# A change to a kernel

A Trainium2 kernel in Tile for eight cores. Each change is traced through the code before it is run; then its result is given, and at the end why.

## The inputs

From the reference program:

~~~python
kernel_name = 'mk_adaln_attn_ffn_d1_seqx_r8_fb44ea'
~~~

The reference program's inputs, by name, type and shape, before any split over the cores:

~~~text
x: bfloat16 [64, 32, 512]
cond_128: bfloat16 [64, 128]
fside_S_0: bfloat16 [32]
L0_cond_W0: bfloat16 [128, 128]
L0_cond_b0: bfloat16 [128]
L0_cond_W1: bfloat16 [128, 128]
L0_cond_b1: bfloat16 [128]
L0_cond_W2: bfloat16 [128, 8]
L0_cond_b2: bfloat16 [8]
L0_cond_weight: bfloat16 [8, 32, 32, 1]
L0_cond_bias_k: bfloat16 [8, 32]
L0_attn_Wq: bfloat16 [512, 512]
L0_attn_Wkv: bfloat16 [512, 32]
L0_attn_Wo: bfloat16 [512, 512]
L0_cond2_weight: bfloat16 [32, 8, 9]
L0_cond2_c_weight: bfloat16 [32, 128]
L0_ffn_W_org: bfloat16 [512, 512]
L0_ffn_lora_down: bfloat16 [8, 512, 64]
L0_ffn_lora_up: bfloat16 [8, 64, 512]
L0_ffn_lora_keys: bfloat16 [8, 128]
L0_ffn_Wq: bfloat16 [128, 512]
~~~

## The kernel

This version passes the check below.

~~~python
import ml_dtypes
import numpy as np
import concourse.bass as bass
from concourse import mybir
from concourse.libnrt import PhysicalAddress, logical_to_physical_core_id
from concourse.replica_groups import get_dma_mask_from_physical
BF = mybir.dt.bfloat16
FP = mybir.dt.float32
HF = mybir.dt.float16
ACTF = mybir.ActivationFunctionType
ALU = mybir.AluOpType
AX = mybir.AxisListType
ET = mybir.EngineType
def input_shard_spec():
    return {
        "x": (("core_a", "core_b", "hbm"), None, None),
        "cond_128": (("core_a", "core_b", "hbm"), None),
    }
def _const_tables():
    p = np.arange(128)
    a = np.zeros((128, 270), np.float32)
    a[:, 0:128] = np.eye(128)
    a[:, 128:132] = (p[:, None] // 32) == np.arange(4)[None, :]
    a[:, 132:136] = 0.25 * (((p[:, None] // 16) % 4) == np.arange(4)[None, :])
    a[:, 136:140] = ((p[:, None] % 32) // 8) == np.arange(4)[None, :]
    a[:, 140:142] = ((p[:, None] // 32) % 2) == np.arange(2)[None, :]
    a[:, 142:270] = (p[:, None] % 32) == (p[None, :] % 32)
    sel = np.zeros((8, 256), np.float32)
    for t in range(2):
        sel[:, 128 * t:128 + 128 * t] = np.arange(8)[:, None] == (4 * t + p[None, :] // 32)
    slopes = np.array([(2.0 ** (-0.25)) ** (i + 1) for i in range(32)], np.float32)
    q = np.arange(32)
    rel = (q[None, :] - q[:, None]).astype(np.float32)
    bias = slopes[None, :, None] * rel[:, None, :]
    bias = np.where((q[None, :] <= q[:, None])[:, None, :], bias, -1e30)
    hi = bias.astype(ml_dtypes.bfloat16)
    lo = np.where(bias > -1e29, bias - hi.astype(np.float32), 0.0)
    b = np.zeros((128, 512), np.float32)
    for j in range(2):
        hs = [8 * n + 4 * j + i for n in (0, 2, 1, 3) for i in range(4)]
        b[64 * j:64 * j + 32] = hi.astype(np.float32)[:, hs].reshape(32, 512)
        b[64 * j + 32:64 * j + 64] = lo[:, hs].reshape(32, 512)
    def split3(z):
        r = []
        for _ in range(3):
            w = z.astype(ml_dtypes.bfloat16).astype(np.float32)
            r.append(w)
            z = z - w
        return np.stack(r)
    c = np.zeros((70, 1152), np.float32)
    for gq in range(8):
        h = 8 * (0, 2, 1, 3)[gq % 4] + 4 * (gq // 4) + p // 32
        k = p % 32
        sl = slice(128 * gq, 128 * gq + 128)
        c[0:16, sl] = np.arange(16)[:, None] == (4 * (gq % 4) + p // 32)[None, :]
        c[32:64, sl] = q[:, None] == k[None, :]
        c[64:67, sl] = split3((slopes[h] * k).astype(np.float32))
        c[67:70, sl] = split3(-slopes[h])
    c[32:64, 1024:] = np.where(q[:, None] > (p % 32)[None, :], -1e30, 0.0)
    c[64:67, 1024:] = 1.0
    c[67:70, 1024:] = (p % 32)[None, :]
    return tuple(z.astype(ml_dtypes.bfloat16) for z in (a, b, sel, c))
def kernel(tc, ins, outs):
    nc = tc.nc
    v, s, g, t_, y_ = nc.vector, nc.scalar, nc.gpsimd, nc.tensor, nc.sync
    out = outs[0]
    ta, tb, ts, tl = _const_tables()
    ca_d = nc.inline_tensor(ta, name="const_a")
    cs_d = nc.inline_tensor(ts, name="const_s")
    cb_d = nc.inline_tensor(tb, name="const_b")
    cl_d = nc.inline_tensor(tl, name="const_l")
    with (
        tc.tile_pool(name="sb", bufs=1) as sb,
        tc.tile_pool(name="psum", bufs=1, space=bass.MemoryType.PSUM) as pp,
    ):
        def sbt(name, shape, dt=BF):
            return sb.tile(shape, dt, name=name, tag=name)
        def ps(t, shape=(128, 512), dt=FP):
            return pp.tile(list(shape), dt, name=f"w{t}", tag=f"w{t}", bufs=2)
        def ps2(t):
            return pp.tile([128, 1024], FP, name=f"S{t}", tag=f"S{t}", bufs=1)
        def bc(ap, dim, n):
            a = ap.unsqueeze(dim)
            sh = list(a.shape)
            sh[dim] = n
            return a.broadcast_to(sh)
        recv = [sbt("recv0", [128, 8, 512])] + [sbt(f"recv1{k}", [128, 8, 256]) for k in range(2)]
        osb = [sbt("osb0", [128, 512])] + [sbt(f"osb1{k}", [128, 256]) for k in range(2)]
        condT, cond = sbt("condT", [128, 8]), sbt("cond", [8, 128])
        W0, W1b, W2b = sbt("W0", [128, 128]), sbt("W1b", [128, 128]), sbt("W2b", [128, 8])
        W1, W2 = sbt("W1", [128, 128], FP), sbt("W2", [128, 8], FP)
        b0, b1, b2 = sbt("b0", [1, 128]), sbt("b1", [1, 128]), sbt("b2", [1, 8])
        ca, cb, csel = sbt("ca", [128, 270]), sbt("cb", [128, 512]), sbt("csel", [8, 256])
        cl = sbt("cl", [70, 1152])
        p32 = sbt("p32", [32, 465])
        x = [sbt(f"x{t}", [128, 512]) for t in range(2)]
        Wq, Wkv, Wo = sbt("Wq", [128, 4, 512]), sbt("Wkv", [128, 4, 32]), sbt("Wo", [128, 4, 512])
        Worg, down, up = sbt("Worg", [128, 4, 512]), sbt("down", [128, 8, 4, 64]), sbt("up", [128, 4, 512])
        Wqf, keys = sbt("Wqf", [128, 512]), sbt("keys", [8, 128])
        ones = sbt("ones", [128, 128])
        xp = [sbt(f"xp{t}", [128, 520]) for t in range(2)]
        ysr = [sbt(f"ysr{t}", [128, 4, 4, 32]) for t in range(2)]
        xr = ins["x"].rearrange("(t b) s h -> t (b s) h", t=2)
        dum = sbt("dum", [128, 1], FP)
        v.memset(dum[:], 0.0)
        v.memset(ones[:], 1.0)
        s.activation(dum[:], dum[:], ACTF.Gelu)
        y_.dma_start(out=condT[:], in_=ins["cond_128"].rearrange("b d -> d b"))
        y_.dma_start(out=W0[:], in_=ins["L0_cond_W0"][:, :])
        y_.dma_start(out=b0[:], in_=ins["L0_cond_b0"][:].unsqueeze(0))
        y_.dma_start(out=W1b[:], in_=ins["L0_cond_W1"][:, :])
        y_.dma_start(out=b1[:], in_=ins["L0_cond_b1"][:].unsqueeze(0))
        g.dma_start(out=W2b[:], in_=ins["L0_cond_W2"][:, :])
        g.dma_start(out=b2[:], in_=ins["L0_cond_b2"][:].unsqueeze(0))
        g.dma_start(out=p32[:, 256:264], in_=ins["L0_cond_bias_k"].rearrange("k o -> o k"))
        y_.dma_start(out=p32[:, 0:256].rearrange("o (k i) -> o k i", k=8),
                     in_=ins["L0_cond_weight"].rearrange("k o i one -> o k (i one)"))
        y_.dma_start(out=ca[:], in_=ca_d[:, :])
        y_.dma_start(out=x[0][:], in_=xr[0])
        y_.dma_start(out=Wkv[:], in_=ins["L0_attn_Wkv"].rearrange("(c p) n -> p c n", p=128))
        y_.dma_start(out=x[1][:], in_=xr[1])
        y_.dma_start(out=cb[:], in_=cb_d[:, :])
        y_.dma_start(out=Wq[:], in_=ins["L0_attn_Wq"].rearrange("(c p) n -> p c n", p=128))
        g.dma_start(out=p32[:, 264:336], in_=ins["L0_cond2_weight"].rearrange("o i t -> o (i t)"))
        g.dma_start(out=p32[:, 336:464], in_=ins["L0_cond2_c_weight"][:, :])
        g.dma_start(out=p32[:, 464:465], in_=ins["fside_S_0"][:].unsqueeze(1))
        g.dma_start(out=cl[:], in_=cl_d[:, :])
        y_.dma_start(out=Worg[:], in_=ins["L0_ffn_W_org"].rearrange("(c p) n -> p c n", p=128))
        g.dma_start(out=cond[:], in_=ins["cond_128"][:, :])
        g.dma_start(out=csel[:], in_=cs_d[:, :])
        g.dma_start(out=keys[:], in_=ins["L0_ffn_lora_keys"][:, :])
        wor = ins["L0_attn_Wo"].rearrange("(n m e) o -> n e m o", n=2, m=4)
        for n in range(2):
            y_.dma_start(out=Wo[64 * n:64 * n + 64], in_=wor[n])
        y_.dma_start(out=Wqf[:], in_=ins["L0_ffn_Wq"][:, :])
        y_.dma_start(out=down[:].rearrange("p e c r -> p e (c r)"),
                     in_=ins["L0_ffn_lora_down"].rearrange("e (p c) r -> p e (c r)", c=4))
        y_.dma_start(out=up[:], in_=ins["L0_ffn_lora_up"].rearrange("(ch e) r o -> (e r) ch o", e=2))
        ident = ca[:, 0:128]
        m4, m8, mg, m2 = ca[:, 128:132], ca[:, 132:136], ca[:, 136:140], ca[:, 140:142]
        ind = ca[:, 142:270]
        with tc.collective(replica_groups=[list(range(8))], shared_outs=[r[:] for r in recv], sems=3) as cc:
            p1 = ps(0)
            t_.matmul(p1[:, 0:8], lhsT=W0[:], rhs=condT[:], start=True, stop=False)
            t_.matmul(p1[:, 0:8], lhsT=b0[:], rhs=ones[0:1, 0:8], start=False, stop=True)
            h1 = sbt("h1", [128, 8], FP)
            s.activation(h1[:], p1[:, 0:8], ACTF.Gelu)
            v.tensor_copy(W1[:], W1b[:])
            v.tensor_copy(W2[:], W2b[:])
            p2 = ps(1)
            t_.matmul(p2[:, 0:8], lhsT=W1[:], rhs=h1[:], start=True, stop=False)
            t_.matmul(p2[:, 0:8], lhsT=b1[:], rhs=ones[0:1, 0:8], start=False, stop=True)
            h2r = sbt("h2r", [128, 8, 32], FP)
            s.activation(h2r[:], bc(p2[:, 0:8], 2, 32), ACTF.Gelu)
            s.activation(dum[:], dum[:], ACTF.Exp)
            p3 = ps(0)
            for t in range(2):
                t_.matmul(p3[:, 8 * t:8 * t + 8],
                          lhsT=h2r[:, 4 * t:4 * t + 4, :].rearrange("p b o -> p (b o)"), rhs=W2[:],
                          start=True, stop=False)
                t_.matmul(p3[:, 8 * t:8 * t + 8], lhsT=ones[0:1, :], rhs=b2[:], start=False, stop=True)
            prep = ps(1)
            t_.matmul(prep[:, 0:264], lhsT=ind[0:32], rhs=p32[:, 0:264], start=True, stop=True)
            lm = sbt("lm", [128, 2], FP)
            v.tensor_reduce(lm[:], p3[:, 0:16].rearrange("p (t k) -> p t k", t=2), AX.X, ALU.max, negate=True)
            att = sbt("att", [128, 2, 8], FP)
            ls = sbt("ls", [128, 2], FP)
            for t in range(2):
                s.activation(att[:, t, :], p3[:, 8 * t:8 * t + 8], ACTF.Exp, bias=lm[:, t:t + 1],
                             accum_out=ls[:, t:t + 1])
            prm = sbt("prm", [128, 264])
            v.tensor_copy(prm[:], prep[:, 0:264])
            lr = sbt("lr", [128, 2], FP)
            aggT, dagb, tmps = [], [], []
            for t, e in ((0, v), (1, g)):
                tmp = sbt(f"aggtmp{t}", [128, 8, 33], FP)
                e.tensor_tensor(tmp[:, :, 0:32], prm[:, 0:256].rearrange("p (k i) -> p k i", k=8),
                                bc(att[:, t, :], 2, 32), ALU.mult)
                e.tensor_tensor(tmp[:, :, 32], prm[:, 256:264], att[:, t, :], ALU.mult)
                tmps.append(tmp)
            for t in range(2):
                agg = sbt(f"agg{t}", [128, 33], FP)
                v.tensor_reduce(agg[:], tmps[t][:].rearrange("p k i -> p i k"), AX.X, ALU.add)
                if t == 0:
                    v.reciprocal(lr[:], ls[:])
                v.tensor_scalar(agg[:], agg[:], lr[:, t:t + 1], None, ALU.mult)
                agt = sbt(f"agt{t}", [128, 32], FP)
                v.transpose(agt[:], agg[:, 0:32])
                ab = sbt(f"aggT{t}", [128, 4, 32], HF)
                v.tensor_tensor(ab[:], bc(agt[:], 1, 4), bc(m4, 2, 32), ALU.mult)
                aggT.append(ab)
                db = sbt(f"dagb{t}", [128, 128], HF)
                s.activation(db[:], ident, ACTF.Copy, scale=agg[:, 32:33])
                dagb.append(db)
            WkR = sbt("WkR", [128, 4, 128])
            for c in range(4):
                g.tensor_copy(WkR[:, c, :].rearrange("p (h d) -> p h d", h=8), bc(Wkv[:, c, 0:16], 1, 8))
            Rm = [[sbt(f"Rm{t}{j}", [70, 128]) for j in range(2)] for t in range(2)]
            Vb = [sbt(f"Vb{t}", [128, 4, 68]) for t in range(2)]
            for t in range(2):
                g.tensor_copy(Vb[t][:, :, 64:68], bc(m4, 1, 4))
                for j in range(2):
                    g.tensor_copy(Rm[t][j][:], cl[:, 1024:1152])
            for t in range(2):
                g.memset(xp[t][:, 0:4], 0.0)
                g.memset(xp[t][:, 516:520], 0.0)
                g.memset(ysr[t][:], 0.0)
            S = [None, None]
            st = [dict(), dict()]
            def stage_sb(t):
                sp = ps2(t)
                for hf in range(2):
                    t_.matmul(sp[:, hf * 512:(hf + 1) * 512], lhsT=ind[64 * hf:64 * hf + 64],
                              rhs=cb[64 * hf:64 * hf + 64], start=True, stop=True, skip_group_check=True)
                S[t] = sp
            def stage_a(t):
                pcT = ps(t)
                for c in range(4):
                    cs_ = slice(c * 128, (c + 1) * 128)
                    t_.matmul(pcT[:, cs_], lhsT=x[t][:, cs_], rhs=aggT[t][:].rearrange("p b o -> p (b o)"),
                              start=True, stop=False)
                    t_.matmul(pcT[:, cs_], lhsT=ones[:], rhs=dagb[t][:], start=False, stop=True)
                cT = sbt(f"cT{t}", [128, 4, 128], HF)
                s.copy(cT[:, 0:2].rearrange("p c n -> p (c n)"), pcT[:, 0:256])
                v.tensor_copy(cT[:, 2:4].rearrange("p c n -> p (c n)"), pcT[:, 256:512])
                st[t]["cT"] = cT
            def stage_kv(t):
                cT = st[t]["cT"]
                pkv = ps(t)
                for c in range(4):
                    t_.matmul(pkv[:, 0:128], lhsT=WkR[:, c, :], rhs=cT[:, c, :],
                              start=(c == 0), stop=(c == 3))
                for c in range(4):
                    t_.matmul(pkv[:, 128:144], lhsT=cT[:, c, :], rhs=Wkv[:, c, 16:32], start=(c == 0), stop=(c == 3))
                Kb = sbt(f"Kb{t}", [128, 4, 4, 32], HF)
                v.tensor_tensor(Kb[:], bc(pkv[:, 0:128].rearrange("p (b k) -> p b k", b=4), 2, 4),
                                bc(bc(m8, 1, 4), 3, 32), ALU.mult)
                Ve = sbt(f"Ve{t}", [128, 4, 16], HF)
                v.tensor_tensor(Ve[:], bc(pkv[:, 128:144], 1, 4), bc(m4, 2, 16), ALU.mult)
                st[t].update(Ve=Ve, Kb=Kb)
            def stage_q(t):
                cT = st[t]["cT"]
                pq = ps(t)
                for i, n in enumerate((0, 2, 1, 3)):
                    for c in range(4):
                        t_.matmul(pq[:, i * 128:(i + 1) * 128], lhsT=Wq[:, c, n * 128:(n + 1) * 128],
                                  rhs=cT[:, c, :], start=(c == 0), stop=(c == 3))
                qT = sbt(f"qT{t}", [128, 4, 128], HF)
                s.copy(qT[:].rearrange("p c n -> p (c n)"), pq[:])
                st[t].update(qT=qT)
            def stage_v(t):
                pv = ps(t)
                t_.matmul(pv[:, 0:64], lhsT=ind, rhs=st[t]["Ve"][:].rearrange("p b d -> p (b d)"), start=True, stop=True)
                v.tensor_tensor(Vb[t][:, :, 0:64].rearrange("p b (h d) -> p b h d", h=4),
                                bc(pv[:, 0:64].rearrange("p (b d) -> p b d", b=4), 2, 4),
                                bc(bc(m4, 1, 4), 3, 16), ALU.mult)
            def stage_s(t):
                qT, Kb = st[t]["qT"], st[t]["Kb"]
                for n in range(4):
                    for hf in range(2):
                        for b in range(4):
                            o = hf * 512 + n * 128
                            t_.matmul(S[t][32 * b:32 * b + 32, o:o + 128],
                                      lhsT=qT[64 * hf:64 * hf + 64, n, 32 * b:32 * b + 32],
                                      rhs=Kb[64 * hf:64 * hf + 64, b].rearrange("p h k -> p (h k)"),
                                      start=False, stop=True, skip_group_check=True)
            def stage_stq(t):
                qT, Kb = st[t]["qT"], st[t]["Kb"]
                ST = [ps(t), ps(t)]
                for b in range(4):
                    for j in range(2):
                        t_.matmul(ST[j][:].rearrange("p (n q) -> p n q", n=4)[:, :, 32 * b:32 * b + 32],
                                  lhsT=Kb[64 * j:64 * j + 64, b].rearrange("p h k -> p (h k)"),
                                  rhs=qT[64 * j:64 * j + 64, :, 32 * b:32 * b + 32],
                                  start=(b == 0), stop=True, skip_group_check=True)
                st[t]["ST"] = ST
                st[t]["AT"] = [sbt(f"AT{t}{j}", [128, 4, 128]) for j in range(2)]
            def stage_max(t, j):
                mx = sbt(f"mx{t}{j}", [128, 16])
                s3 = S[t][:].rearrange("p (h k) -> p h k", h=32)
                with nc.allow_low_precision("row max rounded to bf16"):
                    v.tensor_reduce(mx[:], s3[:, 16 * j:16 * j + 16], AX.X, ALU.max, negate=True)
                st[t][f"mx{j}"] = mx
            def stage_mt(t, j):
                mx = st[t][f"mx{j}"]
                pm = S[t][:, 512 * j:512 * j + 64].bitcast(BF)
                t_.transpose(pm[0:16, 0:128], mx[:], ident)
                s.copy(Rm[t][j][0:16, :], pm[0:16, 0:128])
            def stage_exp(t, j):
                ST, AT = st[t]["ST"][j], st[t]["AT"][j]
                for k in range(4):
                    gq = 4 * j + k
                    t_.matmul(ST[:, 128 * k:128 * k + 128], lhsT=cl[:, 128 * gq:128 * gq + 128], rhs=Rm[t][j][:],
                              start=False, stop=True, skip_group_check=True)
                s.activation(AT[:].rearrange("p g n -> p (g n)"), ST[:], ACTF.Exp)
            def stage_av(t, j):
                AT = st[t]["AT"][j]
                if j == 0:
                    st[t]["pO"] = ps2(t)
                    st[t]["oT"] = sbt(f"oT{t}", [128, 4, 128])
                pO = st[t]["pO"]
                for k in range(4):
                    for b in range(4):
                        t_.matmul(pO[32 * b:32 * b + 32, 512 * j + 68 * k:512 * j + 68 * k + 68],
                                  lhsT=AT[:, k, 32 * b:32 * b + 32], rhs=Vb[t][:, b, :],
                                  start=True, stop=True, skip_group_check=True)
                po = pO[:, 512 * j:512 * j + 272].rearrange("p (g n) -> p g n", g=4)
                rD = sbt(f"rD{t}{j}", [128, 4, 4], FP)
                v.reciprocal(rD[:], po[:, :, 64:68])
                on = sbt(f"on{t}{j}", [128, 256])
                v.tensor_tensor(on[:].rearrange("p (g h d) -> p g h d", g=4, h=4),
                                po[:, :, 0:64].rearrange("p g (h d) -> p g h d", h=4), bc(rD[:], 3, 16), ALU.mult)
                st[t][f"on{j}"] = on
            def stage_ot(t, j):
                on, oT = st[t][f"on{j}"], st[t]["oT"]
                pt = ps(t, (128, 1024), BF)
                for k in range(2):
                    t_.transpose(pt[:, 128 * k:128 * k + 128], on[:, 128 * k:128 * k + 128], ident)
                s.copy(oT[:, j::2], pt[:, 0:256].rearrange("p (c n) -> p c n", c=2))
            def stage_o(t):
                oT = st[t]["oT"]
                px = ps(t)
                for c in (0, 2, 1, 3):
                    t_.matmul(px[:], lhsT=oT[:, c, :], rhs=Wo[:, c, :], start=(c == 0), stop=(c == 3))
                v.tensor_tensor(xp[t][:, 4:516], px[:], x[t][:], ALU.add)
            def stage_conv(t):
                yT = sbt(f"yT{t}", [128, 4, 128])
                py = ps2(t)
                for c in range(4):
                    for tt in range(-1, 9):
                        for r in range(2):
                            rs = slice(64 * r, 64 * r + 64)
                            o = py[:, 512 * r + 66 * c:512 * r + 66 * c + 66]
                            if tt < 0:
                                t_.matmul(o, lhsT=ones[rs, :], rhs=dctx[t][rs, :], start=True, stop=False)
                            else:
                                t_.matmul(o, lhsT=xp[t][rs, c + tt:c + tt + 509:4], rhs=Wc[rs, tt, :],
                                          start=False, stop=(tt == 8))
                for r in range(2):
                    pv = py[:, 512 * r:512 * r + 264].rearrange("p (c n) -> p c n", c=4)
                    v.tensor_copy(ysr[t][:, :, 2 * r:2 * r + 2, 0], pv[:, :, 64:66])
                    s.copy(yT[:, :, 64 * r:64 * r + 64], pv[:, :, 0:64])
                st[t]["yT"] = yT
            def stage_router(t):
                pl = ps(t)
                for c in range(4):
                    t_.matmul(pl[:, 0:8], lhsT=ysr[t][:, c].rearrange("p b o -> p (b o)"), rhs=G[:, c, :],
                              start=(c == 0), stop=(c == 3))
                rm = sbt(f"rm{t}", [128, 1], FP)
                v.tensor_reduce(rm[:], pl[:, 0:8], AX.X, ALU.max, negate=True)
                re = sbt(f"re{t}", [128, 8], FP)
                rsum = sbt(f"rsum{t}", [128, 1], FP)
                s.activation(re[:], pl[:, 0:8], ACTF.Exp, bias=rm[:], accum_out=rsum[:])
                rr = sbt(f"rr{t}", [128, 1], FP)
                v.reciprocal(rr[:], rsum[:])
                co = sbt(f"co{t}", [128, 8, 64])
                v.tensor_scalar(co[:], bc(re[:], 2, 64), rr[:], None, ALU.mult)
                st[t]["co"] = co
            def stage_h(t):
                yT = st[t]["yT"]
                ph = ps(t)
                for n in range(4):
                    for c in range(4):
                        t_.matmul(ph[:, n * 128:(n + 1) * 128],
                                  lhsT=downc[:, c, n * 128:(n + 1) * 128], rhs=yT[:, c, :],
                                  start=(c == 0), stop=(c == 3))
                st[t]["ph"] = ph
            def stage_hs(t):
                ph, co = st[t]["ph"], st[t]["co"]
                pC = ps(t)
                for c in range(4):
                    t_.matmul(pC[:, 4 * c:4 * c + 4], lhsT=co[:, 2 * c:2 * c + 2, :].rearrange("p e r -> p (e r)"),
                              rhs=ident[:, 0:128:32], start=True, stop=True)
                Cc = sbt(f"Cc{t}", [128, 16], FP)
                v.tensor_copy(Cc[:], pC[:, 0:16])
                hs = sbt(f"hs{t}", [128, 4, 128])
                v.tensor_tensor(hs[:].rearrange("p c (b n) -> p (c b) n", b=4),
                                ph[:].rearrange("p (cb n) -> p cb n", n=32), bc(Cc[:], 2, 32), ALU.mult)
                st[t]["hs"] = hs
            def stage_base(t):
                yT = st[t]["yT"]
                po = ps2(t)
                for c in range(4):
                    t_.matmul(po[:, 0:512], lhsT=yT[:, c, :], rhs=WoT[:, c, :], start=(c == 0), stop=(c == 3))
                st[t]["po"] = po
            def stage_out(t):
                po, hs = st[t]["po"], st[t]["hs"]
                pieces = [(0, 0, 512)] if t == 0 else [(1, 0, 256), (2, 256, 512)]
                for k, lo_, hi_ in pieces:
                    for c in range(4):
                        t_.matmul(po[:, lo_:hi_], lhsT=hs[:, c, :], rhs=up[:, c, lo_:hi_], start=False, stop=(c == 3),
                                  skip_group_check=True)
                    v.tensor_tensor(osb[k][:], po[:, lo_:hi_], xp[t][:, 4 + lo_:4 + hi_], ALU.add)
            def send(pieces, first):
                for arm in tc.SwitchCoreId([ET.Pool], n=128):
                    r = arm.logical % 8
                    root = logical_to_physical_core_id(arm.logical - r, arm.pa.node_id)
                    rpa = PhysicalAddress.from_phys(root)
                    for k in pieces:
                        if r != 0:
                            cc.remote_dma(recv[k][:, r], osb[k][:], pid=rpa.pnc, routing_id=rpa.rid,
                                          dma_engine_mask=get_dma_mask_from_physical(arm.pa.phys, root),
                                          remote_sem=cc.sems[k])
                        else:
                            if first and k == pieces[0]:
                                cc.wait_entry_barrier(synchronizes=[])
                            tot = sum(
                                bin(get_dma_mask_from_physical(
                                    logical_to_physical_core_id(arm.logical + q, arm.pa.node_id), arm.pa.phys)).count("1")
                                for q in range(1, 8))
                            cc.wait_inc(cc.sems[k], tot, acquire=[recv[k][:]])
            def prep_conv():
                prep2 = ps(1)
                t_.matmul(prep2[:, 0:201], lhsT=ind[0:32], rhs=p32[:, 264:465], start=True, stop=True)
                prm2 = sbt("prm2", [128, 201])
                s.copy(prm2[:], prep2[:, 0:201])
                E = sbt("convE", [128, 9, 4, 8])
                wv = prm2[:, 0:72].rearrange("p (i t) -> p t i", i=8)
                g.tensor_tensor(E[:], bc(wv, 2, 4), bc(bc(mg, 1, 9), 3, 8), ALU.mult)
                ETr = sbt("convET", [128, 9, 32])
                v.transpose(ETr[:].rearrange("p t o -> p (t o)"), E[:].rearrange("p t a b -> p (t a b)"))
                Wc = sbt("Wc", [128, 9, 66])
                g.tensor_tensor(Wc[:, :, 0:64].rearrange("p t (b o) -> p t b o", b=2), bc(ETr[:], 2, 2),
                                bc(bc(m2, 1, 9), 3, 32), ALU.mult)
                wsum = sbt("wsum", [128, 9], FP)
                v.tensor_reduce(wsum[:], ETr[:], AX.X, ALU.add)
                g.tensor_tensor(Wc[:, :, 64:66], bc(wsum[:], 2, 2), bc(m2, 1, 9), ALU.mult)
                return prm2, Wc
            def prep_ctx(t):
                pr = ps(t)
                t_.matmul(pr[:, 0:128], lhsT=csel[:, 128 * t:128 * t + 128], rhs=cond[:], start=True, stop=True)
                cj = sbt(f"cj{t}", [128, 128], FP)
                v.tensor_tensor(cj[:], pr[:, 0:128], prm2[:, 72:200], ALU.mult)
                cs = sbt(f"cs{t}", [128, 1], FP)
                v.tensor_reduce(cs[:], cj[:], AX.X, ALU.add)
                g.tensor_tensor(cs[:], cs[:], prm2[:, 200:201], ALU.add)
                dc = sbt(f"dctx{t}", [128, 66])
                for r in range(2):
                    rs = slice(64 * r, 64 * r + 64)
                    g.tensor_scalar(dc[rs, 0:64], ident[rs, rs], cs[rs], None, ALU.mult)
                g.tensor_scalar(dc[:, 64:66], m2, cs[:], None, ALU.mult)
                return dc
            def prep_router():
                pk = ps(1)
                t_.matmul(pk[:, 0:8], lhsT=keys[:], rhs=ident[0:8, 0:8], start=True, stop=True)
                kT = sbt("kT", [128, 8])
                s.copy(kT[:], pk[:, 0:8])
                pg = ps(1)
                for c in range(4):
                    t_.matmul(pg[:, 8 * c:8 * c + 8], lhsT=Wqf[:, c::4], rhs=kT[:], start=True, stop=True)
                G = sbt("G", [128, 4, 8])
                s.activation(G[:].rearrange("p c e -> p (c e)"), pg[:, 0:32], ACTF.Copy,
                             scale=float(1.0 / (32.0 * np.sqrt(128.0))))
                return G
            WoT = sbt("WoT", [128, 4, 512])
            def prep_wot(c, t, eng):
                pw = ps(t, (128, 1024), BF)
                for oc in range(4):
                    t_.transpose(pw[:, oc * 128:(oc + 1) * 128], Worg[:, oc, c::4], ident)
                eng(WoT[:, c, :], pw[:, 0:512])
            stage_a(0)
            stage_sb(0)
            stage_a(1)
            stage_kv(0)
            stage_sb(1)
            stage_q(0)
            stage_kv(1)
            stage_v(0)
            stage_s(0)
            stage_stq(0)
            stage_q(1)
            stage_max(0, 0)
            stage_v(1)
            stage_max(0, 1)
            stage_mt(0, 0)
            stage_s(1)
            stage_exp(0, 0)
            stage_mt(0, 1)
            stage_stq(1)
            stage_max(1, 0)
            stage_exp(0, 1)
            stage_max(1, 1)
            stage_av(0, 0)
            stage_mt(1, 0)
            stage_av(0, 1)
            stage_exp(1, 0)
            stage_mt(1, 1)
            stage_ot(0, 0)
            stage_exp(1, 1)
            stage_ot(0, 1)
            prm2, Wc = prep_conv()
            dctx = [prep_ctx(t) for t in range(2)]
            stage_av(1, 0)
            stage_o(0)
            prep_wot(0, 0, v.tensor_copy)
            stage_av(1, 1)
            G = prep_router()
            downc = sbt("downc", [128, 4, 512])
            for c in range(4):
                g.tensor_copy(downc[:, c, :].rearrange("p (e r) -> p e r", e=8), down[:, :, c, :])
            stage_ot(1, 0)
            prep_wot(1, 0, s.copy)
            stage_ot(1, 1)
            stage_conv(0)
            prep_wot(2, 0, s.copy)
            prep_wot(3, 0, s.copy)
            stage_o(1)
            stage_router(0)
            stage_h(0)
            stage_base(0)
            stage_conv(1)
            stage_hs(0)
            stage_out(0)
            send([0], True)
            stage_router(1)
            stage_h(1)
            stage_base(1)
            stage_hs(1)
            stage_out(1)
            send([1, 2], False)
        o4 = out.rearrange("(r t b) s h -> t (b s) r h", r=8, t=2)
        for arm in tc.SwitchCoreId([ET.SP], n=128):
            if arm.logical % 8 == 0:
                for k, t, lo_, hi_ in ((0, 0, 0, 512), (1, 1, 0, 256), (2, 1, 256, 512)):
                    y_.dma_start(out=o4[t][:, 0, lo_:hi_], in_=osb[k][:])
                    y_.dma_start(out=o4[t][:, 1:8, lo_:hi_], in_=recv[k][:, 1:8])
~~~

## The check

Each version is built for the chip and then run in the instruction-level simulator with its race detector on. The run must end, and the outputs must be finite and agree with the reference within bounds. A version can fail by a data race, a semaphore race, a deadlock, NaN or inf, wrong values, a read of memory that it has not written, or a refusal by the build. The simulator fills memory that was never written with NaN and refuses most reads of bytes that still belong to an earlier tile. Tile gives a tile its slot at its first write; tiles of one tag take their slots in the order in which the code first writes them, while other ready work may be reordered; a deadlock over slots is found when the kernel is built.

## Change 1, to the kernel above

~~~diff
--- before.py
+++ after.py
@@ -88,11 +88,11 @@
         osb = [sbt("osb0", [128, 512])] + [sbt(f"osb1{k}", [128, 256]) for k in range(2)]
         condT, cond = sbt("condT", [128, 8]), sbt("cond", [8, 128])
         W0, W1b, W2b = sbt("W0", [128, 128]), sbt("W1b", [128, 128]), sbt("W2b", [128, 8])
-        W1, W2 = sbt("W1", [128, 128], FP), sbt("W2", [128, 8], FP)
+        W2 = sbt("W2", [128, 8], FP)
         b0, b1, b2 = sbt("b0", [1, 128]), sbt("b1", [1, 128]), sbt("b2", [1, 8])
         ca, cb, csel = sbt("ca", [128, 270]), sbt("cb", [128, 512]), sbt("csel", [8, 256])
         cl = sbt("cl", [70, 1152])
-        p32 = sbt("p32", [32, 465])
+        p32, p32c = sbt("p32", [32, 8, 33]), sbt("p32c", [32, 201])
         x = [sbt(f"x{t}", [128, 512]) for t in range(2)]
         Wq, Wkv, Wo = sbt("Wq", [128, 4, 512]), sbt("Wkv", [128, 4, 32]), sbt("Wo", [128, 4, 512])
         Worg, down, up = sbt("Worg", [128, 4, 512]), sbt("down", [128, 8, 4, 64]), sbt("up", [128, 4, 512])
@@ -110,80 +110,85 @@
         y_.dma_start(out=b0[:], in_=ins["L0_cond_b0"][:].unsqueeze(0))
         y_.dma_start(out=W1b[:], in_=ins["L0_cond_W1"][:, :])
         y_.dma_start(out=b1[:], in_=ins["L0_cond_b1"][:].unsqueeze(0))
-        g.dma_start(out=W2b[:], in_=ins["L0_cond_W2"][:, :])
-        g.dma_start(out=b2[:], in_=ins["L0_cond_b2"][:].unsqueeze(0))
-        g.dma_start(out=p32[:, 256:264], in_=ins["L0_cond_bias_k"].rearrange("k o -> o k"))
-        y_.dma_start(out=p32[:, 0:256].rearrange("o (k i) -> o k i", k=8),
-                     in_=ins["L0_cond_weight"].rearrange("k o i one -> o k (i one)"))
+        y_.dma_start(out=p32[:, :, 0:32], in_=ins["L0_cond_weight"].rearrange("k o i one -> o k (i one)"))
         y_.dma_start(out=ca[:], in_=ca_d[:, :])
         y_.dma_start(out=x[0][:], in_=xr[0])
         y_.dma_start(out=Wkv[:], in_=ins["L0_attn_Wkv"].rearrange("(c p) n -> p c n", p=128))
         y_.dma_start(out=x[1][:], in_=xr[1])
         y_.dma_start(out=cb[:], in_=cb_d[:, :])
         y_.dma_start(out=Wq[:], in_=ins["L0_attn_Wq"].rearrange("(c p) n -> p c n", p=128))
-        g.dma_start(out=p32[:, 264:336], in_=ins["L0_cond2_weight"].rearrange("o i t -> o (i t)"))
-        g.dma_start(out=p32[:, 336:464], in_=ins["L0_cond2_c_weight"][:, :])
-        g.dma_start(out=p32[:, 464:465], in_=ins["fside_S_0"][:].unsqueeze(1))
-        g.dma_start(out=cl[:], in_=cl_d[:, :])
-        y_.dma_start(out=Worg[:], in_=ins["L0_ffn_W_org"].rearrange("(c p) n -> p c n", p=128))
-        g.dma_start(out=cond[:], in_=ins["cond_128"][:, :])
-        g.dma_start(out=csel[:], in_=cs_d[:, :])
-        g.dma_start(out=keys[:], in_=ins["L0_ffn_lora_keys"][:, :])
+        y_.dma_start(out=cl[:], in_=cl_d[:, :])
         wor = ins["L0_attn_Wo"].rearrange("(n m e) o -> n e m o", n=2, m=4)
         for n in range(2):
             y_.dma_start(out=Wo[64 * n:64 * n + 64], in_=wor[n])
-        y_.dma_start(out=Wqf[:], in_=ins["L0_ffn_Wq"][:, :])
+        y_.dma_start(out=Worg[:], in_=ins["L0_ffn_W_org"].rearrange("(c p) n -> p c n", p=128))
         y_.dma_start(out=down[:].rearrange("p e c r -> p e (c r)"),
                      in_=ins["L0_ffn_lora_down"].rearrange("e (p c) r -> p e (c r)", c=4))
+        y_.dma_start(out=Wqf[:], in_=ins["L0_ffn_Wq"][:, :])
         y_.dma_start(out=up[:], in_=ins["L0_ffn_lora_up"].rearrange("(ch e) r o -> (e r) ch o", e=2))
+        g.dma_start(out=W2b[:], in_=ins["L0_cond_W2"][:, :])
+        g.dma_start(out=b2[:], in_=ins["L0_cond_b2"][:].unsqueeze(0))
+        g.dma_start(out=csel[:], in_=cs_d[:, :])
+        g.dma_start(out=p32[:, :, 32], in_=ins["L0_cond_bias_k"].rearrange("k o -> o k"))
+        g.dma_start(out=p32c[:, 0:72], in_=ins["L0_cond2_weight"].rearrange("o i t -> o (i t)"))
+        g.dma_start(out=p32c[:, 72:200], in_=ins["L0_cond2_c_weight"][:, :])
+        g.dma_start(out=p32c[:, 200:201], in_=ins["fside_S_0"][:].unsqueeze(1))
+        g.dma_start(out=cond[:], in_=ins["cond_128"][:, :])
         ident = ca[:, 0:128]
         m4, m8, mg, m2 = ca[:, 128:132], ca[:, 132:136], ca[:, 136:140], ca[:, 140:142]
         ind = ca[:, 142:270]
-        with tc.collective(replica_groups=[list(range(8))], shared_outs=[r[:] for r in recv], sems=3) as cc:
+        with (
+            tc.collective(replica_groups=[list(range(8))], shared_outs=[r[:] for r in recv], sems=3) as cc,
+            tc.manual_schedule(engines={ET.PE, ET.Activation, ET.DVE, ET.Pool}),
+        ):
+            warm = ps2(1)
+            def spin(n):
+                for _ in range(n):
+                    t_.matmul(warm[:, 0:128], lhsT=ones[:], rhs=ones[:], start=True, stop=True)
+            spin(20)
             p1 = ps(0)
             t_.matmul(p1[:, 0:8], lhsT=W0[:], rhs=condT[:], start=True, stop=False)
             t_.matmul(p1[:, 0:8], lhsT=b0[:], rhs=ones[0:1, 0:8], start=False, stop=True)
-            h1 = sbt("h1", [128, 8], FP)
+            h1, h1h, h1l = sbt("h1", [128, 8], FP), sbt("h1h", [128, 8]), sbt("h1l", [128, 8])
+            s.activation(h1h[:], p1[:, 0:8], ACTF.Gelu)
             s.activation(h1[:], p1[:, 0:8], ACTF.Gelu)
-            v.tensor_copy(W1[:], W1b[:])
+            v.tensor_tensor(h1l[:], h1[:], h1h[:], ALU.subtract)
+            spin(5)
+            p2 = ps(1)
+            t_.matmul(p2[:, 0:8], lhsT=b1[:], rhs=ones[0:1, 0:8], start=True, stop=False)
+            t_.matmul(p2[:, 0:8], lhsT=W1b[:], rhs=h1h[:], start=False, stop=False)
+            t_.matmul(p2[:, 0:8], lhsT=W1b[:], rhs=h1l[:], start=False, stop=True)
+            h2 = sbt("h2", [128, 8], FP)
+            s.activation(h2[:], p2[:, 0:8], ACTF.Gelu)
+            s.activation(dum[:], h2[:, 0:1], ACTF.Exp, scale=0.0)
             v.tensor_copy(W2[:], W2b[:])
-            p2 = ps(1)
-            t_.matmul(p2[:, 0:8], lhsT=W1[:], rhs=h1[:], start=True, stop=False)
-            t_.matmul(p2[:, 0:8], lhsT=b1[:], rhs=ones[0:1, 0:8], start=False, stop=True)
-            h2r = sbt("h2r", [128, 8, 32], FP)
-            s.activation(h2r[:], bc(p2[:, 0:8], 2, 32), ACTF.Gelu)
-            s.activation(dum[:], dum[:], ACTF.Exp)
+            spin(3)
             p3 = ps(0)
+            t_.matmul(p3[0:8, 0:8], lhsT=h2[:], rhs=W2[:], start=True, stop=False)
+            t_.matmul(p3[0:8, 0:8], lhsT=ones[0:1, 0:8], rhs=b2[:], start=False, stop=True)
+            lm = sbt("lm", [8, 1], FP)
+            v.tensor_reduce(lm[:], p3[0:8, 0:8], AX.X, ALU.max, negate=True)
+            att, ls, lr = sbt("att", [8, 8], FP), sbt("ls", [8, 1], FP), sbt("lr", [8, 1], FP)
+            att16 = sbt("att16", [8, 8], HF)
+            s.activation(att[:], p3[0:8, 0:8], ACTF.Exp, bias=lm[:], accum_out=ls[:])
+            prep = ps(1)
+            t_.matmul(prep[:, 0:264], lhsT=ind[0:32], rhs=p32[:].rearrange("p k i -> p (k i)"), start=True, stop=True)
+            prm = sbt("prm", [128, 8, 33])
+            s.copy(prm[:].rearrange("p k i -> p (k i)"), prep[:, 0:264])
+            v.reciprocal(lr[:], ls[:])
+            v.tensor_scalar(att16[:], att[:], lr[:], None, ALU.mult)
+            spin(8)
+            patt = ps(0)
             for t in range(2):
-                t_.matmul(p3[:, 8 * t:8 * t + 8],
-                          lhsT=h2r[:, 4 * t:4 * t + 4, :].rearrange("p b o -> p (b o)"), rhs=W2[:],
-                          start=True, stop=False)
-                t_.matmul(p3[:, 8 * t:8 * t + 8], lhsT=ones[0:1, :], rhs=b2[:], start=False, stop=True)
-            prep = ps(1)
-            t_.matmul(prep[:, 0:264], lhsT=ind[0:32], rhs=p32[:, 0:264], start=True, stop=True)
-            lm = sbt("lm", [128, 2], FP)
-            v.tensor_reduce(lm[:], p3[:, 0:16].rearrange("p (t k) -> p t k", t=2), AX.X, ALU.max, negate=True)
-            att = sbt("att", [128, 2, 8], FP)
-            ls = sbt("ls", [128, 2], FP)
+                t_.matmul(patt[:, 8 * t:8 * t + 8], lhsT=csel[:, 128 * t:128 * t + 128], rhs=att16[:],
+                          start=True, stop=True)
+            spin(12)
+            aggT, dagb = [], []
             for t in range(2):
-                s.activation(att[:, t, :], p3[:, 8 * t:8 * t + 8], ACTF.Exp, bias=lm[:, t:t + 1],
-                             accum_out=ls[:, t:t + 1])
-            prm = sbt("prm", [128, 264])
-            v.tensor_copy(prm[:], prep[:, 0:264])
-            lr = sbt("lr", [128, 2], FP)
-            aggT, dagb, tmps = [], [], []
-            for t, e in ((0, v), (1, g)):
                 tmp = sbt(f"aggtmp{t}", [128, 8, 33], FP)
-                e.tensor_tensor(tmp[:, :, 0:32], prm[:, 0:256].rearrange("p (k i) -> p k i", k=8),
-                                bc(att[:, t, :], 2, 32), ALU.mult)
-                e.tensor_tensor(tmp[:, :, 32], prm[:, 256:264], att[:, t, :], ALU.mult)
-                tmps.append(tmp)
-            for t in range(2):
+                v.tensor_tensor(tmp[:], prm[:], bc(patt[:, 8 * t:8 * t + 8], 2, 33), ALU.mult)
                 agg = sbt(f"agg{t}", [128, 33], FP)
-                v.tensor_reduce(agg[:], tmps[t][:].rearrange("p k i -> p i k"), AX.X, ALU.add)
-                if t == 0:
-                    v.reciprocal(lr[:], ls[:])
-                v.tensor_scalar(agg[:], agg[:], lr[:, t:t + 1], None, ALU.mult)
+                v.tensor_reduce(agg[:], tmp[:].rearrange("p k i -> p i k"), AX.X, ALU.add)
                 agt = sbt(f"agt{t}", [128, 32], FP)
                 v.transpose(agt[:], agg[:, 0:32])
                 ab = sbt(f"aggT{t}", [128, 4, 32], HF)
@@ -199,12 +204,15 @@
             Vb = [sbt(f"Vb{t}", [128, 4, 68]) for t in range(2)]
             for t in range(2):
                 g.tensor_copy(Vb[t][:, :, 64:68], bc(m4, 1, 4))
-                for j in range(2):
-                    g.tensor_copy(Rm[t][j][:], cl[:, 1024:1152])
-            for t in range(2):
                 g.memset(xp[t][:, 0:4], 0.0)
                 g.memset(xp[t][:, 516:520], 0.0)
-                g.memset(ysr[t][:], 0.0)
+            g.dma_start(out=keys[:], in_=ins["L0_ffn_lora_keys"][:, :])
+            def prep_pool():
+                for t in range(2):
+                    for j in range(2):
+                        g.tensor_copy(Rm[t][j][:], cl[:, 1024:1152])
+                for t in range(2):
+                    g.memset(ysr[t][:], 0.0)
             S = [None, None]
             st = [dict(), dict()]
             def stage_sb(t):
@@ -218,11 +226,15 @@
                 for c in range(4):
                     cs_ = slice(c * 128, (c + 1) * 128)
                     t_.matmul(pcT[:, cs_], lhsT=x[t][:, cs_], rhs=aggT[t][:].rearrange("p b o -> p (b o)"),
-                              start=True, stop=False)
-                    t_.matmul(pcT[:, cs_], lhsT=ones[:], rhs=dagb[t][:], start=False, stop=True)
+                              start=(c == 0), stop=True, skip_group_check=True)
+                t_.matmul(pcT[:].rearrange("p (c n) -> p c n", c=4), lhsT=ones[:], rhs=bc(dagb[t][:], 1, 4),
+                          start=False, stop=True, skip_group_check=True)
                 cT = sbt(f"cT{t}", [128, 4, 128], HF)
                 s.copy(cT[:, 0:2].rearrange("p c n -> p (c n)"), pcT[:, 0:256])
-                v.tensor_copy(cT[:, 2:4].rearrange("p c n -> p (c n)"), pcT[:, 256:512])
+                if t == 0:
+                    s.copy(cT[:, 2:4].rearrange("p c n -> p (c n)"), pcT[:, 256:512])
+                else:
+                    v.tensor_copy(cT[:, 2:4].rearrange("p c n -> p (c n)"), pcT[:, 256:512])
                 st[t]["cT"] = cT
             def stage_kv(t):
                 cT = st[t]["cT"]
@@ -409,63 +421,70 @@
                                     logical_to_physical_core_id(arm.logical + q, arm.pa.node_id), arm.pa.phys)).count("1")
                                 for q in range(1, 8))
                             cc.wait_inc(cc.sems[k], tot, acquire=[recv[k][:]])
-            def prep_conv():
-                prep2 = ps(1)
-                t_.matmul(prep2[:, 0:201], lhsT=ind[0:32], rhs=p32[:, 264:465], start=True, stop=True)
-                prm2 = sbt("prm2", [128, 201])
-                s.copy(prm2[:], prep2[:, 0:201])
-                E = sbt("convE", [128, 9, 4, 8])
+            cj = [sbt(f"cj{t}", [128, 128], FP) for t in range(2)]
+            prm2 = sbt("prm2", [128, 457])
+            ETr, Wc = sbt("convET", [128, 9, 32]), sbt("Wc", [128, 9, 66])
+            E = sbt("convE", [128, 9, 4, 8])
+            wsum = sbt("wsum", [128, 9], FP)
+            dctx = [sbt(f"dctx{t}", [128, 66]) for t in range(2)]
+            cs = [sbt(f"cs{t}", [128, 1], FP) for t in range(2)]
+            def prep_conv_a():
+                pm = ps(1)
+                t_.matmul(pm[:, 0:201], lhsT=ind[0:32], rhs=p32c[:], start=True, stop=True, skip_group_check=True)
+                for t in range(2):
+                    t_.matmul(pm[:, 201 + 128 * t:329 + 128 * t], lhsT=csel[:, 128 * t:128 * t + 128], rhs=cond[:],
+                              start=True, stop=True)
+                s.copy(prm2[:], pm[:, 0:457])
                 wv = prm2[:, 0:72].rearrange("p (i t) -> p t i", i=8)
                 g.tensor_tensor(E[:], bc(wv, 2, 4), bc(bc(mg, 1, 9), 3, 8), ALU.mult)
-                ETr = sbt("convET", [128, 9, 32])
+                for t in range(2):
+                    g.tensor_tensor(cj[t][:], prm2[:, 201 + 128 * t:329 + 128 * t], prm2[:, 72:200], ALU.mult)
+            def prep_conv_b():
                 v.transpose(ETr[:].rearrange("p t o -> p (t o)"), E[:].rearrange("p t a b -> p (t a b)"))
-                Wc = sbt("Wc", [128, 9, 66])
                 g.tensor_tensor(Wc[:, :, 0:64].rearrange("p t (b o) -> p t b o", b=2), bc(ETr[:], 2, 2),
                                 bc(bc(m2, 1, 9), 3, 32), ALU.mult)
-                wsum = sbt("wsum", [128, 9], FP)
+            def prep_conv_c():
                 v.tensor_reduce(wsum[:], ETr[:], AX.X, ALU.add)
                 g.tensor_tensor(Wc[:, :, 64:66], bc(wsum[:], 2, 2), bc(m2, 1, 9), ALU.mult)
-                return prm2, Wc
             def prep_ctx(t):
-                pr = ps(t)
-                t_.matmul(pr[:, 0:128], lhsT=csel[:, 128 * t:128 * t + 128], rhs=cond[:], start=True, stop=True)
-                cj = sbt(f"cj{t}", [128, 128], FP)
-                v.tensor_tensor(cj[:], pr[:, 0:128], prm2[:, 72:200], ALU.mult)
-                cs = sbt(f"cs{t}", [128, 1], FP)
-                v.tensor_reduce(cs[:], cj[:], AX.X, ALU.add)
-                g.tensor_tensor(cs[:], cs[:], prm2[:, 200:201], ALU.add)
-                dc = sbt(f"dctx{t}", [128, 66])
+                v.tensor_reduce(cs[t][:], cj[t][:], AX.X, ALU.add)
+            def prep_dctx(t):
+                g.tensor_tensor(cs[t][:], cs[t][:], prm2[:, 200:201], ALU.add)
                 for r in range(2):
                     rs = slice(64 * r, 64 * r + 64)
-                    g.tensor_scalar(dc[rs, 0:64], ident[rs, rs], cs[rs], None, ALU.mult)
-                g.tensor_scalar(dc[:, 64:66], m2, cs[:], None, ALU.mult)
-                return dc
-            def prep_router():
-                pk = ps(1)
+                    g.tensor_scalar(dctx[t][rs, 0:64], ident[rs, rs], cs[t][rs], None, ALU.mult)
+                g.tensor_scalar(dctx[t][:, 64:66], m2, cs[t][:], None, ALU.mult)
+            G = sbt("G", [128, 4, 8])
+            def prep_router(t):
+                pk = ps(t)
                 t_.matmul(pk[:, 0:8], lhsT=keys[:], rhs=ident[0:8, 0:8], start=True, stop=True)
                 kT = sbt("kT", [128, 8])
                 s.copy(kT[:], pk[:, 0:8])
-                pg = ps(1)
-                for c in range(4):
-                    t_.matmul(pg[:, 8 * c:8 * c + 8], lhsT=Wqf[:, c::4], rhs=kT[:], start=True, stop=True)
-                G = sbt("G", [128, 4, 8])
-                s.activation(G[:].rearrange("p c e -> p (c e)"), pg[:, 0:32], ACTF.Copy,
+                for c in range(4):
+                    t_.matmul(pk[:, 64 + 8 * c:72 + 8 * c], lhsT=Wqf[:, c::4], rhs=kT[:], start=True, stop=True)
+                s.activation(G[:].rearrange("p c e -> p (c e)"), pk[:, 64:96], ACTF.Copy,
                              scale=float(1.0 / (32.0 * np.sqrt(128.0))))
-                return G
             WoT = sbt("WoT", [128, 4, 512])
-            def prep_wot(c, t, eng):
-                pw = ps(t, (128, 1024), BF)
+            downc = sbt("downc", [128, 4, 512])
+            def prep_wot_t(c):
+                if c == 0:
+                    st[0]["pw"] = pp.tile([128, 4, 512], BF, name="S0", tag="S0", bufs=1)
+                pw = st[0]["pw"]
                 for oc in range(4):
-                    t_.transpose(pw[:, oc * 128:(oc + 1) * 128], Worg[:, oc, c::4], ident)
-                eng(WoT[:, c, :], pw[:, 0:512])
+                    t_.transpose(pw[:, c, oc * 128:(oc + 1) * 128], Worg[:, oc, c::4], ident)
+            def prep_wot_e(c, eng):
+                eng(WoT[:, c, :], st[0]["pw"][:, c, :])
             stage_a(0)
             stage_sb(0)
             stage_a(1)
+            prep_conv_a()
             stage_kv(0)
             stage_sb(1)
             stage_q(0)
             stage_kv(1)
             stage_v(0)
+            prep_pool()
+            prep_conv_b()
             stage_s(0)
             stage_stq(0)
             stage_q(1)
@@ -480,40 +499,45 @@
             stage_max(1, 0)
             stage_exp(0, 1)
             stage_max(1, 1)
+            stage_mt(1, 0)
             stage_av(0, 0)
-            stage_mt(1, 0)
+            stage_exp(1, 0)
             stage_av(0, 1)
-            stage_exp(1, 0)
             stage_mt(1, 1)
             stage_ot(0, 0)
             stage_exp(1, 1)
+            stage_av(1, 0)
             stage_ot(0, 1)
-            prm2, Wc = prep_conv()
-            dctx = [prep_ctx(t) for t in range(2)]
-            stage_av(1, 0)
-            stage_o(0)
-            prep_wot(0, 0, v.tensor_copy)
-            stage_av(1, 1)
-            G = prep_router()
-            downc = sbt("downc", [128, 4, 512])
+            for t in range(2):
+                prep_ctx(t)
+                prep_dctx(t)
+            prep_conv_c()
             for c in range(4):
                 g.tensor_copy(downc[:, c, :].rearrange("p (e r) -> p e r", e=8), down[:, :, c, :])
+            prep_wot_t(0)
+            prep_wot_t(1)
+            stage_o(0)
+            stage_av(1, 1)
             stage_ot(1, 0)
-            prep_wot(1, 0, s.copy)
+            prep_wot_t(2)
+            prep_wot_t(3)
+            prep_wot_e(0, s.copy)
+            prep_wot_e(1, s.copy)
             stage_ot(1, 1)
+            prep_wot_e(2, s.copy)
+            prep_wot_e(3, s.copy)
+            stage_o(1)
+            prep_router(0)
             stage_conv(0)
-            prep_wot(2, 0, s.copy)
-            prep_wot(3, 0, s.copy)
-            stage_o(1)
             stage_router(0)
             stage_h(0)
+            stage_conv(1)
             stage_base(0)
-            stage_conv(1)
             stage_hs(0)
+            stage_router(1)
+            stage_h(1)
             stage_out(0)
             send([0], True)
-            stage_router(1)
-            stage_h(1)
             stage_base(1)
             stage_hs(1)
             stage_out(1)
~~~

### Trace

1. Hunks in order.
 - Tile declarations: `W1` goes; `p32` becomes `[32, 8, 33]`, `p32c` `[32, 201]` is new.
 - DMA list: reordered; `cl` moves to SP; `cond_weight` fills `p32[:, :, 0:32]`, the bias `p32[:, :, 32]`; the conv parameters go to `p32c`.
 - `tc.manual_schedule` over PE, Activation, DVE, Pool; `warm` in S1; `spin`.
 - Head: `h1h`/`h1l` split, softmax on 8 partitions, `patt` (w0), `prep` (w1), `tmp` now all on DVE.
 - `prep_pool` takes over the `Rm` copies and the `ysr` memsets; `keys` DMA moves.
 - `stage_a`: one start per bank, one 512-column `dagb` matmul.
 - `prep_conv_a/b/c`, `prep_ctx`, `prep_dctx`, `prep_router(t)`, `prep_wot_t/e` (S0 tile).
 - Main order: stages moved.

2. Do the split tiles have writers for every byte read? `rhs=p32[:].rearrange("p k i -> p (k i)")` reads 264 columns: 8 x 32 from the SP DMA, 8 x 1 from the Pool DMA at index 32. All 264 are covered. `p32c` has 0:72, 72:200, 200:201, which is all 201. `prep[:, 0:264]` goes into `prm` `[128, 8, 33]`, the same count. No bytes are left unwritten. The `cl` copy on SP is a plain copy from a bf16 table into a bf16 tile. The Trainium skill lets the SP queue do plain copies and bars only casts there; none occurs.

3. Does the condition network still give the same value? `h1h` is bf16 of the Gelu, `h1l` = `h1 - h1h` from the fp32 copy, and both multiply `W1b`. Together they carry about 16 bits of `h1`. The group on `p2[:, 0:8]`: bias with `start=True`, then two with `start=False`. One bank, one clear; the sum is right. `p3[0:8, 0:8]`: `lhsT=h2[:]` is [128, 8], `rhs=W2` [128, 8], output [8 batches, 8 kernels]; the bias uses `ones[0:1, 0:8]` x `b2`. `W2` is copied from `W2b` above it. `dum` reads `h2` with `scale=0.0`, so Exp of 0.

4. Does the spread to 128 rows pick the right batch? `csel[r, 128t+p]` is 1 where r = 4t + p//32. For t=0, p=0 row 0; t=0, p=127 row 3; t=1, p=127 row 7. The removed code had `h2r[:, 4 * t:4 * t + 4, :]` at p = 32b + o, the same map. `att16` already has `lr` in it, so dropping the later multiply is consistent. `tmp` is `prm * bc(patt...)`: one SBUF and one PSUM input, within the limit of one PSUM tensor input per VectorE instruction. Index 32 holds the bias weighting, so `agg[:, 32:33]` keeps its meaning. bf16 `csel` with fp16 `att16` are both 2-byte operands.

5. Do the written-bits in `stage_a` work? `pcT` is 512 fp32, one bank. c=0 has `start=True` over 128 partitions: all bits in the bank clear, columns 0:128 are set. c=1 with start false finds its columns clear and overwrites; c=3 the same. Then the `dagb` matmul, 512 columns with a zero-step outer dim, finds all bits set and adds. The Trainium skill's PSUM page gives exactly this idiom: `first_mm` only on the first matmul in the bank, others on disjoint columns. Sum over k of 1 * dagb[k, n] is the diagonal at n for each c, as before.

6. `pm` in `prep_conv_a`: columns 0:201, 201:329, 329:457, inside 512. Later starts clear bits, not data, and nothing accumulates afterwards. `prm2` is 457 wide and copied whole. Rounding the selected `cond` to bf16 loses nothing, since `csel` picks one bf16 value. Pool then reads only `prm2`, `mg` and other SBUF tiles, so its ban on PSUM is kept.

7. Is there a slot cycle under code order? A cycle needs a tile first written before a later-coded access to the tile it replaces.
 - S1: `warm` ends at `spin(12)`; `S[1]` from `stage_sb(1)` to `stage_mt(1, 1)`; `pO` from `stage_av(1, 0)`, two entries after that, to `stage_av(1, 1)`; `py` in `stage_conv(1)`; `po` in `stage_base(1)`. No overlap.
 - S0: `S[0]` ends at `stage_mt(0, 1)`, before `stage_av(0, 0)`; `pO` ends with `on` in `stage_av(0, 1)`, before `prep_wot_t(0)`; `pw` ends at `prep_wot_e(3, ...)`, before `stage_conv(0)`; `stage_base(0)` follows.
 - w0, two slots: p1, p3, patt, pcT, pkv, pq, pv, then both ST. The next is `pt` in `stage_ot(0, 0)`, after both `stage_exp(0, *)`. Late: px, pk, pl, ph, pC; pC takes pl's slot while ph waits for `stage_hs(0)`.
 - w1: p2, prep, pcT, pm, pkv, pq, pv, both ST, then `stage_ot(1, 0)` after both exps, px, pl, ph, pC.
 Every wait points back in the code, so no cycle.

8. `pw` is `[128, 4, 512]` bf16: 4096 bytes, like the S0 tiles. c=0 and 1 fill bank 0 of it, c=2 and 3 bank 1; each 128-wide transpose is 256 bytes on an even start. All are written before the first `prep_wot_e`. Two-byte transposes clear bits only in these banks, and no accumulation is open there.

9. `prep_router`: columns 64:96 of `pk` are written after `kT` has been copied from 0:8, because their `rhs` is `kT`. `G` reads 64:96 only. `keys` is loaded in code well above.

10. Moved producers. `Rm` copies in `prep_pool` precede `stage_mt(0, 0)`, so rows 0:16 are overwritten later, not earlier. `ysr` memset precedes `stage_conv`. `E` is written before `prep_conv_b`; `ETr` before `prep_conv_c`; `dctx` and `Wc` before `stage_conv(0)`; `downc` before `stage_h(0)`; `WoT` before `stage_base(0)`. `prep_ctx(t)` needs `cj`, written in `prep_conv_a`.

11. Does `po` of t=0 keep its bits between `stage_base(0)` and `stage_out(0)`? In between stand pC, pl and ph, in w0 and w1 banks, and no S0 write. Kept.

12. Same-bank concurrency: a mixed K such as 32 then 8 in `pm` starts at row 0 each time, so no two different row tiles meet there. ACT and DVE both read `pcT` for t=1; the tracker orders two engines on one bank. `warm` has no reader, only PE writes in order.

13. `send` has the same waits, and `cc.sems[k]` counts are untouched; on the root the Pool waits follow all Pool work of the code except the second `send`. The body of `manual_schedule` is not printed, so how it treats `SwitchCoreId` is not established here.

14. Weighing: no step found a fault. The riskiest new access is the 512-column accumulating `dagb` matmul in `stage_a`; `start=(c == 0)` closes it. Next is slot order under the fixed schedule, closed by the placement of `prep_wot_e(3, s.copy)` above `stage_conv(0)`. The forecast is a pass, with the unseen manual schedule as the remaining doubt.

Verdict before the run: it passes the check (chance of passing: 79 in 100).

### Result

The version passed the check.

## Why change 1 passed

A near version deadlocked:

~~~text
concourse.bass_interp.DeadlockException: Deadlock detected!
Tile w1_505 (needed by I-507, InstMatmult from kernel.py::284) is waiting for a slot of tag 'w1' (without tag= or offset=, a tile's tag is its name) of pool 'psum' (bufs=2); all of that tag's slots are held by w1_328, w1_504.
If the tiles on a line above must be live at the same time, raise bufs= for their tag or give some of them another tag.
Core 0, ins I-508, InstMatmult from kernel.py::284 deadlocked waiting for instruction I-507, InstMatmult from kernel.py::284 to start in instruction I-508
[cut]
~~~

From that version to this one (the hunks that bear on the fault; one other is left out):

~~~diff
--- before.py
+++ after.py
@@ -422,6 +422,6 @@
                                 for q in range(1, 8))
                             cc.wait_inc(cc.sems[k], tot, acquire=[recv[k][:]])
-            pmisc = None
-            prm2 = sbt("prm2", [128, 201])
+            cj = [sbt(f"cj{t}", [128, 128], FP) for t in range(2)]
+            prm2 = sbt("prm2", [128, 457])
             ETr, Wc = sbt("convET", [128, 9, 32]), sbt("Wc", [128, 9, 66])
             E = sbt("convE", [128, 9, 4, 8])
@@ -431,12 +431,13 @@
             def prep_conv_a():
                 pm = ps(1)
-                t_.matmul(pm[:, 0:201], lhsT=ind[0:32], rhs=p32c[:], start=True, stop=True)
+                t_.matmul(pm[:, 0:201], lhsT=ind[0:32], rhs=p32c[:], start=True, stop=True, skip_group_check=True)
                 for t in range(2):
-                    t_.matmul(pm[:, 256 + 128 * t:384 + 128 * t], lhsT=csel[:, 128 * t:128 * t + 128], rhs=cond[:],
+                    t_.matmul(pm[:, 201 + 128 * t:329 + 128 * t], lhsT=csel[:, 128 * t:128 * t + 128], rhs=cond[:],
                               start=True, stop=True)
-                s.copy(prm2[:], pm[:, 0:201])
+                s.copy(prm2[:], pm[:, 0:457])
                 wv = prm2[:, 0:72].rearrange("p (i t) -> p t i", i=8)
                 g.tensor_tensor(E[:], bc(wv, 2, 4), bc(bc(mg, 1, 9), 3, 8), ALU.mult)
-                return pm
+                for t in range(2):
+                    g.tensor_tensor(cj[t][:], prm2[:, 201 + 128 * t:329 + 128 * t], prm2[:, 72:200], ALU.mult)
             def prep_conv_b():
                 v.transpose(ETr[:].rearrange("p t o -> p (t o)"), E[:].rearrange("p t a b -> p (t a b)"))
@@ -447,7 +448,5 @@
                 g.tensor_tensor(Wc[:, :, 64:66], bc(wsum[:], 2, 2), bc(m2, 1, 9), ALU.mult)
             def prep_ctx(t):
-                cj = sbt(f"cj{t}", [128, 128], FP)
-                v.tensor_tensor(cj[:], pmisc[:, 256 + 128 * t:384 + 128 * t], prm2[:, 72:200], ALU.mult)
-                v.tensor_reduce(cs[t][:], cj[:], AX.X, ALU.add)
+                v.tensor_reduce(cs[t][:], cj[t][:], AX.X, ALU.add)
             def prep_dctx(t):
                 g.tensor_tensor(cs[t][:], cs[t][:], prm2[:, 200:201], ALU.add)
@@ -479,5 +478,5 @@
             stage_sb(0)
             stage_a(1)
-            pmisc = prep_conv_a()
+            prep_conv_a()
             stage_kv(0)
             stage_sb(1)
~~~

The easiest place to break was tag `w1`, two slots, at `ST = [ps(t), ps(t)]` in `stage_stq(1)`, which needs both. What keeps it right is `s.copy(prm2[:], pm[:, 0:457])` in `prep_conv_a`: it is the last read of `pm`, and `cj` is then built on Pool from `prm2`, so `pm` is released long before `stage_stq(1)`.

In the near version only `pm[:, 0:201]` was copied and the tile was returned as `pmisc`. `prep_ctx` read it with `v.tensor_tensor(cj[:], pmisc[:, 256 + 128 * t:384 + 128 * t], ...)`, placed after `stage_ot(0, 1)` and so after `stage_stq(1)` in the code. One slot stayed held while both ST tiles were wanted. The message says `w1_505` waits while `w1_328` and `w1_504` hold the slots; likely `w1_328` is `pmisc` and `w1_504`, `w1_505` are the two ST tiles. The reader that would free the slot stands behind the stages that need it, under a fixed order.

The rule comes from the message and the code: a tag with two slots cannot hold three live tiles. The added `skip_group_check=True` and `scale=0.0` do not bear on this. A deadlock found while building gives no program, so nothing reaches a chip.

The trace in hindsight. The forecast was right. Step 7 decided it with the right test, but it lists `pm` without quoting its last reader; step 6 has it copied whole into `prm2`, with only Pool reading the copy. Step 14 closes slot order with `prep_wot_e(3, s.copy)`, which concerns S0, not the tight `w1` tag.

Step 7, "two entries after that": false; `stage_av(1, 0)` is the third entry after `stage_mt(1, 1)`, behind `stage_ot(0, 0)` and `stage_exp(1, 1)`. Its conclusion stands.

Step 2, "bars only casts there": false; the Trainium skill's DMA page also keeps accumulating DMAs off the SP queue. The `cl` copy does neither, so the conclusion stands.

Step 13, "the Pool waits follow all Pool work": false for `cc.wait_inc`, which by default executes nothing and makes later accesses of `recv[k]` wait.

Step 13 left the unprinted `manual_schedule` open; the pass settles that doubt for the checker.

To carry over. When a change loads extra results into a shared PSUM tile under a fixed instruction order, find the tile's last reader and check that it stands before any later stage that needs all slots of the same tag.
